# A change to a kernel

A Trainium2 kernel in raw Bass. Each change is traced through the code before it is run; then its result is given, and at the end why.

## The inputs

From the reference program:

~~~python
kernel_name = 'mk_prb_d1_jaxref_r8_9ae71d'
_drawn_inputs = setup_inputs
def setup_inputs(seed: int=0):
    np.random.seed(seed)
    _w = jnp.asarray
    def _L0_attn_setup():
        import jax, jax.numpy as jnp
        import numpy as np
        IN_DIM = 128
        OUT_DIM = 128
        key = jax.random.key(seed)
        ks = jax.random.split(key, 7)
        B, S = (4, 256)
        x = jax.random.normal(ks[0], (B, S, IN_DIM), dtype=jnp.float32)
        s = 1.0 / np.sqrt(IN_DIM)
        Wk = jax.random.uniform(ks[1], (OUT_DIM, IN_DIM), minval=-s, maxval=s, dtype=jnp.float32)
        Wq = jax.random.uniform(ks[2], (OUT_DIM, IN_DIM), minval=-s, maxval=s, dtype=jnp.float32)
        Wv = jax.random.uniform(ks[3], (OUT_DIM, IN_DIM), minval=-s, maxval=s, dtype=jnp.float32)
        bk = jax.random.uniform(ks[4], (OUT_DIM,), minval=-s, maxval=s, dtype=jnp.float32)
        bq = jax.random.uniform(ks[5], (OUT_DIM,), minval=-s, maxval=s, dtype=jnp.float32)
        bv = jax.random.uniform(ks[6], (OUT_DIM,), minval=-s, maxval=s, dtype=jnp.float32)
        return {'x': x, 'Wk': Wk, 'bk': bk, 'Wq': Wq, 'bq': bq, 'Wv': Wv, 'bv': bv}
    _L0_attn_in = _L0_attn_setup()
    def _L0_ffn_setup():
        import jax, jax.numpy as jnp
        import numpy as np
        D_MODEL = 128
        D_HIDDEN = 512
        NUM_BANKS = 16
        NUM_SELECTED = 2
        key = jax.random.key(seed)
        ks = jax.random.split(key, 7)
        s = 0.02
        return {'tensor': jax.random.normal(ks[0], (4, 128, D_MODEL), dtype=jnp.float32), 'Wr': jax.random.normal(ks[1], (D_MODEL, NUM_BANKS), dtype=jnp.float32) * s, 'br': jnp.zeros((NUM_BANKS,), dtype=jnp.float32), 'W1': jax.random.normal(ks[2], (NUM_BANKS, D_MODEL, D_HIDDEN), dtype=jnp.float32) * s, 'b1': jnp.zeros((NUM_BANKS, D_HIDDEN), dtype=jnp.float32), 'W2': jax.random.normal(ks[3], (NUM_BANKS, D_HIDDEN, D_MODEL), dtype=jnp.float32) * s, 'b2': jnp.zeros((NUM_BANKS, D_MODEL), dtype=jnp.float32)}
    _L0_ffn_in = _L0_ffn_setup()
    _d = {'L0_attn_x': _L0_attn_in['x'], 'L0_attn_Wk': _L0_attn_in['Wk'], 'L0_attn_bk': _L0_attn_in['bk'], 'L0_attn_Wq': _L0_attn_in['Wq'], 'L0_attn_bq': _L0_attn_in['bq'], 'L0_attn_Wv': _L0_attn_in['Wv'], 'L0_attn_bv': _L0_attn_in['bv'], 'L0_ffn_Wr': _L0_ffn_in['Wr'], 'L0_ffn_br': _L0_ffn_in['br'], 'L0_ffn_W1': _L0_ffn_in['W1'], 'L0_ffn_b1': _L0_ffn_in['b1'], 'L0_ffn_W2': _L0_ffn_in['W2'], 'L0_ffn_b2': _L0_ffn_in['b2']}
    _x0 = _d['L0_attn_x']
    _d['L0_attn_x'] = jax.random.normal(jax.random.fold_in(jax.random.key(seed), 1), (2, 1024, 128), dtype=_x0.dtype)
    del _x0
    return _d
def setup_inputs(seed=0):
    import zlib
    import numpy as np
    out = dict(_drawn_inputs(seed))
    spreads = {'L0_ffn_br': (0.0, 0.617), 'L0_ffn_b1': (0.0, 0.8), 'L0_ffn_b2': (0.0, 0.621)}
    factors = {'L0_attn_bk': 64.0,
     'L0_attn_bq': 30.672,
     'L0_ffn_Wr': 3.811,
     'L0_ffn_W1': 7.095,
     'L0_ffn_W2': 5.466,
     'L0_attn_Wq': 3.09}
    for name, (base, spread) in spreads.items():
        noise = np.random.default_rng([zlib.crc32(name.encode()), seed]).standard_normal(out[name].shape)
        drawn = base * np.exp(spread * noise) if base else spread * noise
        out[name] = jnp.asarray(drawn.astype(out[name].dtype))
    for name, factor in factors.items():
        out[name] = (out[name] * factor).astype(out[name].dtype)
    return out
~~~

## The kernel

This version passes the check below. Parts that the changes do not touch are left out, as marked.

~~~python
from contextlib import ExitStack
import concourse.bass as bass
from concourse import mybir
ALU = mybir.AluOpType
ACT = mybir.ActivationFunctionType
AX = mybir.AxisListType
F32 = mybir.dt.float32
F16 = mybir.dt.float16
BF16 = mybir.dt.bfloat16
I32 = mybir.dt.int32
P = 128
HUGE = 3.0e38
def attention_and_top2_experts(nc, x, Wk, bk, Wq, bq, Wv, bv, Wr, br, W1, b1, W2, b2, out):
    B, S, D = x.shape
    E = Wr.shape[1]
    HID = W1.shape[2]
    K = 2
    NT = B * S // P
    TB = S // P
    NCH = HID // P
    TILES = K * NT + E - 1
    EPS = 1e-5
    SCALE = float(D) ** -0.5
    G = 4
    NG = NT // G
    assert D == P and HID == NCH * P
    ROW = 2 * D + 4
    W1_HI, W1_LO, KIT_AT = 0, HID, 2 * HID
    W2_HI, W2_LO, SEL, B2F = 0, HID, 2 * HID, (2 * HID + P) // 2
    CF = B2F + D
    KIT = 2 * (CF + 1)
    EW = KIT_AT + KIT
    RAW = 6
    WG = 2
    NST, NHB, NYB = 6, 3, 6
    XG = 12
    NXG = -(-TILES // XG)
    NYL = 8
    TYL = NT // NYL
    WARM_UP = 14
    LATE = 2
    slots_dram = nc.dram_tensor("slots_dram", (P * TILES, ROW // 2), I32).ap()
    pairs_dram = nc.dram_tensor("pairs_dram", (NT * P * K, D), F32).ap()
    with ExitStack() as ctx:
        def sb(name, shape, dt):
            return ctx.enter_context(nc.sbuf_tensor(name, shape, dt))
        def sem(name):
            return ctx.enter_context(nc.semaphore(name))
        xin = sb("xin", [P, NT, D], F32)
        xn = sb("xn", [P, NT, D], F32)
        xT = sb("xT", [P, NT * P], F32)
        qT = sb("qT", [P, NT * P], F32)
        kT = sb("kT", [P, NT * P], F32)
        v = sb("v", [P, NT, D], F32)
        wts = sb("wts", [P, E, EW], F16)
        raw = sb("raw", [P, RAW, 2, HID], F32)
        probsT0 = sb("probsT0", [P, 2, G * P], F32)
        wr = sb("wr", [P, E], F32)
        brb = sb("brb", [P, E], F32)
        bqk = sb("bqk", [P, 2], F32)
        bvb = sb("bvb", [P, D], F32)
        b1rows = sb("b1rows", [P, HID], F32)
        b1parts = [sb(f"b1parts{n}", [P, HID], F16) for n in range(2)]
        stats = sb("stats", [P, NT, 6], F32)
        mv = sb("mv", [P, NT, 2], F32)
        std = sb("std", [P, NT], F32)
        rstd = sb("rstd", [P, NT], F32)
        epsc = sb("epsc", [P, 1], F32)
        ident = sb("ident", [P, P], F32)
        ident16 = sb("ident16", [P, P], F16)
        causal = sb("causal", [P, S], BF16)
        before = sb("before", [P, P], F16)
        ones16 = sb("ones16", [P, P], F16)
        ones = sb("ones", [P, P], F32)
        tileno = sb("tileno", [P, 1], F32)
        scratch_i = sb("scratch_i", [P, 1], I32)
        past = sb("past", [P, E], F32)
        blank = sb("blank", [P, ROW // 2], I32)
        chosen = sb("chosen", [P, E, NT], F16)
        best = sb("best", [P, K, NT], F32)
        pick = sb("pick", [P, NT], F32)
        exsum = sb("exsum", [P, NT], F32)
        gap = sb("gap", [P, NT], F32)
        posk = sb("posk", [P, K, NT], F32)
        posi = sb("posi", [P, K, NT], I32)
        posr = sb("posr", [P, K, NT], I32)
        slotrow = sb("slotrow", [P, K, NT], I32)
        cnt = sb("cnt", [P, E], I32)
        ntile = sb("ntile", [P, E], I32)
        ntilef = sb("ntilef", [P, E], F32)
        cum = sb("cum", [P, E], F32)
        start = sb("start", [P, E], F32)
        expertf = sb("expertf", [P, 1], F32)
        expert = sb("expert", [P, 1], I32)
        sumsq = sb("sumsq", [P, E], F32)
        b1sum = sb("b1sum", [P, E], F32)
        expo = sb("expo", [P, E], I32)
        expo2 = sb("expo2", [P, E], I32)
        pw = sb("pw", [P, E], I32)
        wscale = sb("wscale", [P, E], F32)
        b1s = sb("b1s", [P, 1], F32)
# ... lines 102 to 105 left out
        rinv = sb("rinv", [P, NT], F32)
        slot_space = sb("slot_space", [P, TILES * ROW], F16)
        slots = slot_space[:, :].rearrange("p (t c) -> p t c", t=TILES)
        rows = slot_space[:, 0:K * NT * ROW].rearrange("p (k t c) -> p k t c", k=K, t=NT)
        stage_w, hid_w, xslot_w, ybuf_w = NST * KIT, NHB * 2 * HID, 3 * 2 * D, NYB * 2 * D
        space = sb("space", [P, stage_w + ybuf_w], F16)
        stage = space[:, 0:stage_w].rearrange("p (s c) -> p s c", s=NST)
        ybuf = space[:, stage_w:stage_w + ybuf_w].bitcast(F32).rearrange("p (s d) -> p s d", s=NYB)
        taken = [0]
        def early(n, parts=P):
            a = 2 * taken[0]
            taken[0] += n
            assert 2 * taken[0] <= stage_w + ybuf_w
            return space[0:parts, a:a + 2 * n].bitcast(F32)
        def per_expert(n=1):
            return early(n * E * NT).rearrange("p (e t) -> p e t", t=NT)
        wqkv = early(3 * D).rearrange("p (n d) -> p n d", n=3)
        wqkvT = early(3 * D).rearrange("p (n d) -> p n d", n=3)
        b1cols = early(E * NCH).rearrange("p (e c) -> p e c", e=E)
        b1sq = early(E * NCH).rearrange("p (e c) -> p e c", e=E)
        rev, keep = per_expert(), per_expert()
        lg, lg2, hit, ex, incl, pos = (per_expert() for _ in range(6))
        oh = early(K * E * NT).rearrange("p (k e t) -> p k e t", k=K, e=E)
        hid = xT[:, 0:hid_w // 2].bitcast(F16).rearrange("p (s a h) -> p s a h", s=NHB, a=2)
        xslot = xT[:, hid_w // 2:(hid_w + xslot_w) // 2].bitcast(F16).rearrange("p (s c) -> p s c", s=3)
        probsT = [probsT0, xT[:, 0:2 * G * P].rearrange("p (a n) -> p a n", a=2)]
        probs = xn[:, :, :].rearrange("p t d -> p (t d)").rearrange("p (a n) -> p a n", a=2)
        pairs = raw[:, 0:4, :, :].rearrange("p r w h -> p (r w h)").rearrange(
            "p (t k d) -> p t k d", k=K, d=D)
        slots_f = slot_space[:, :].bitcast(F32).rearrange("p (t c) -> p t c", t=TILES)
        rows_f = slot_space[:, 0:K * NT * ROW].bitcast(F32).rearrange("p (k t c) -> p k t c", k=K, t=NT)
        slots_i = slot_space[:, :].bitcast(I32).rearrange(
            "p (t c) -> p t c", t=TILES)
        rows_i = slot_space[:, 0:K * NT * ROW].bitcast(I32).rearrange(
            "p (k t c) -> p k t c", k=K, t=NT)
        wts_f = wts[:, :, :].rearrange("p e c -> p (e c)").bitcast(F32).rearrange("p (e c) -> p e c", e=E)
        stage_f = space[:, 0:stage_w].bitcast(F32).rearrange(
            "p (s c) -> p s c", s=NST)
        wts_i = wts[:, :, :].rearrange("p e c -> p (e c)").bitcast(I32).rearrange("p (e c) -> p e c", e=E)
        stage_i = space[:, 0:stage_w].bitcast(I32).rearrange("p (s c) -> p s c", s=NST)
        pS = [ctx.enter_context(nc.psum_tensor(f"pS{n}", [P, 1024], F32)) for n in range(2)]
        pT = [ctx.enter_context(nc.psum_tensor(f"pT{n}", [P, 512], F32)) for n in range(2)]
        pO = [ctx.enter_context(nc.psum_tensor(f"pO{n}", [P, 512], F32)) for n in range(2)]
        def pA(n):
            return pS[n % 4 // 2][:, 512 * (n % 2):512 * (n % 2) + 512]
        x_in = [sem(f"x_in{g}") for g in range(NG)]
        router_in = sem("router_in")
        proj_in = sem("proj_in")
        b1cols_in = sem("b1cols_in")
        bias_in = sem("bias_in")
        b2_in = sem("b2_in")
        w_in = [sem(f"w_in{n}") for n in range(E // 2)]
        blank_sent = sem("blank_sent")
        rows_sent = sem("rows_sent")
        slots_in = [sem(f"slots_in{n}") for n in range(NXG)]
        staged = [sem(f"staged{n}") for n in range(NST)]
        y_sent = [sem(f"y_sent{n}") for n in range(NYB)]
        pairs_in = [sem(f"pairs_in{n}") for n in range(NYL)]
        out_sent = sem("out_sent")
        ident_made = sem("ident_made")
        blank_made = sem("blank_made")
        consts = sem("consts")
        pool_step = sem("pool_step")
        dve_step = sem("dve_step")
        wT_done = sem("wT_done")
        wT_copied = sem("wT_copied")
        var_done = sem("var_done")
# ... lines 173 to 176 left out
        hi_rows = sem("hi_rows")
        lo_rows = sem("lo_rows")
        rows_done = sem("rows_done")
        logits_done = sem("logits_done")
        chosen_done = sem("chosen_done")
# ... lines 182 to 200 left out
        max_done = sem("max_done")
        exp_done = sem("exp_done")
# ... lines 203 to 223 left out
        def high_part(e):
            return wts[:, e, 0:4 * HID].rearrange("p (w a h) -> p w a h", w=2, a=2)[:, :, 0, :]
        def low_part(e):
            return wts[:, e, 0:4 * HID].rearrange("p (w a h) -> p w a h", w=2, a=2)[:, :, 1, :]
        block = ctx.enter_context(nc.Block())
        def groups_until(t):
            return sum(-(-(u % TB + 1) // G) for u in range(t))
        SQUARES = {3: (6,), 4: (7,), 5: (8,), 6: (9,), 8: (10,), 9: (11,), 11: (12,), 12: (13,)}
        SCALES = {-1: (0, 1, 2), 5: (3,), 7: (4,), 10: (5,)}
        HIGH = {0: (2,), 1: (3,), 2: (4,), 3: (5,), 5: (6,), 6: (7,), 7: (8,), 8: (9,)}
        LOW = {0: (0,), 1: (1,), 2: (2,), 3: (3,), 4: (4,), 5: (5,), 7: (6,), 8: (7,), 9: (8,), 11: (9,)}
        B1_AT = 11
        POOL_HIGH = (0, 1, 10, 11, 13, 15)
        SCALES_LATE, GROUPS_LATE = 2, (6, 7)
        HIGH_LATE = {3: (12,), 5: (14,)}
        POOL_HIGH_LATE = {2: 4, 4: 5}
        LOW_LATE = {5: (12,), 6: (13,), 7: (14,), 8: (15,)}
        B1_HIGH_LATE, B1_LOW_LATE, B1_SECOND = 3, 4, WG * GROUPS_LATE[0]
        def sums_bank(g):
            if g in GROUPS_LATE:
                return pT[SCALES_LATE % 2]
            return pO[[t for t in SCALES if g in SCALES[t]][0] % 2]
        @block.sync
        def _(sp):
            def load_x(g):
                sp.dma_start(xin[:, G * g:G * g + G, :], x_v[:, G * g:G * g + G, :]).then_inc(x_in[g], 16)
            load_x(0)
            load_x(1)
            sp.dma_start(wr[:, :], Wr).then_inc(router_in, 16)
            load_x(2)
            sp.dma_start(brb[:, :], br.rearrange("(a e) -> a e", a=1).broadcast_to([P, E])).then_inc(router_in, 16)
            load_x(3)
            for n, w in enumerate((Wq, Wk, Wv)):
                sp.dma_start(wqkv[:, n, :], w).then_inc(proj_in, 16)
            sp.dma_start(bqk[:, 0:1], bq.rearrange("(p a) -> p a", a=1)).then_inc(proj_in, 16)
            sp.dma_start(bqk[:, 1:2], bk.rearrange("(p a) -> p a", a=1)).then_inc(proj_in, 16)
            def load_weights(n):
                if 2 * n >= RAW:
                    sp.wait_ge(wlo_done, 2 * n - RAW + 2)
                r = 2 * n % RAW
                sp.dma_start(raw[:, r:r + 2, 0, :], w1_v[:, 2 * n:2 * n + 2, :]).then_inc(w_in[n], 16)
                sp.dma_start(raw[:, r:r + 2, 1, :], w2_v[:, 2 * n:2 * n + 2, :]).then_inc(w_in[n], 16)
            load_weights(0)
            sp.dma_start(b1cols[:, :, :], b1.rearrange("e (p c) -> p e c", p=P)).then_inc(b1cols_in, 16)
            load_weights(1)
            load_weights(2)
            sp.dma_start(bvb[:, :], bv.rearrange("(a d) -> a d", a=1).broadcast_to([P, D])).then_inc(bias_in, 16)
            sp.wait_ge(blank_made, 1)
            for at in (0, 32):
                sp.dma_start(b1rows[at:at + E, :], b1).then_inc(bias_in, 16)
            sp.dma_start(slots_v, blank[:, None, :].broadcast_to([P, TILES, ROW // 2])).then_inc(blank_sent, 16)
            sp.dma_start(wts_f[:, :, KIT_AT // 2 + B2F:KIT_AT // 2 + B2F + D],
                         b2.rearrange("(a e) d -> a e d", a=1).broadcast_to([P, E, D])).then_inc(b2_in, 16)
            for n in range(RAW // 2, E // 2 - 2):
                load_weights(n)
            def load_kit(j):
                e = nc.s_assert_within(
                    sp.value_load(expert[j:j + 1, 0:1]), 0, min(j, E - 1),
                    skip_runtime_bounds_check_because="every expert has a tile")
                if j < E:
                    sp.wait_ge(wlo_done, j + 1)
                if j >= NST:
                    sp.wait_ge(y_done, j - NST + 1)
                sp.dma_start(stage_i[:, j % NST, :],
                             wts_i[:, bass.ds(e, 1), KIT_AT // 2:EW // 2].rearrange("p a c -> p (a c)")).then_inc(staged[j % NST], 16)
            sp.wait_ge(expert_done, 1)
            sp.wait_ge(b2_in, 16)
            for j in range(NST):
                load_kit(j)
            load_weights(E // 2 - 2)
            sp.wait_ge(rows_sent, 16 * K * NT)
            for n in range(NXG):
                a, z = XG * n, min(XG * n + XG, TILES)
                sp.dma_start(slots_i[:, a:z, :], slots_v[:, a:z, :]).then_inc(slots_in[n], 16)
                if n == 0:
                    load_weights(E // 2 - 1)
            for j in range(NST, TILES):
                load_kit(j)
            for n in range(NYB):
                sp.wait_ge(y_sent[n], 16 * len(range(n, TILES, NYB)))
            for n in range(NYL):
                sp.dma_start(pairs[:, TYL * n:TYL * n + TYL, :, :],
                             pairs_v[:, TYL * n:TYL * n + TYL, :, :]).then_inc(pairs_in[n], 16)
            for n in range(NYL):
                sp.wait_ge(res_done, n + 1)
                sp.dma_start(out_v[:, TYL * n:TYL * n + TYL, :], xin[:, TYL * n:TYL * n + TYL, :]).then_inc(out_sent, 16)
            sp.wait_ge(out_sent, 16 * NYL)
        @block.gpsimd
        def _(pool):
            made = [0]
            def step(ins):
                made[0] += 1
                ins.then_inc(pool_step, 1)
                pool.wait_ge(pool_step, made[0])
# ... lines 318 to 322 left out
            pool.memset(wscale[:, :], 0.0)
            step(pool.memset(blank[:, :].bitcast(F32), 0.0))
            pool.iota(blank[:, D:D + 1], pattern=[[0, 1]], base=1 << 20,
                      channel_multiplier=0).then_inc(blank_made, 1)
            pool.memset(before[:, :], 1.0)
            for e in range(E):
                pool.memset(rev[:, e, :], float(E - e))
# ... lines 330 to 349 left out
            def rows_lo(g):
                here = slice(G * g, G * g + G)
                pool.wait_ge(hi_rows, g + 1)
                pool.tensor_tensor(rows[:, 0, here, D:2 * D], xn[:, here, :], rows[:, 0, here, 0:D],
                                   ALU.subtract).then_inc(lo_rows, 1)
            for half in range(2):
                rows_lo(half)
                step(pool.affine_select(out=sel, in_=sel, compare_op=ALU.not_equal, fill=1.0,
                                        base=-32 * half, pattern=[[-1, E], [0, P]], channel_multiplier=1))
            for g in range(2, NG):
                rows_lo(g)
            def high(n):
                e = POOL_HIGH[n]
                pool.wait_ge(scale_done, e // WG + 1)
                pool.tensor_tensor(high_part(e), raw[:, e % RAW, :, :],
                                   wscale[:, e:e + 1, None].broadcast_to([P, 2, HID]), ALU.mult).then_inc(whi_pool, 1)
            pool.wait_ge(bias_in, 16 * 3)
            for g in range(NG):
                pool.wait_ge(xn_done, g + 1)
                here = slice(G * g, G * g + G)
                pool.tensor_tensor(xin[:, here, :], xin[:, here, :], bvb[:, None, :].broadcast_to([P, G, D]),
                                   ALU.add).then_inc(xbv_done, 1)
            for n in range(2):
                high(n)
            pool.wait_ge(blank_sent, 16)
            pool.wait_ge(rows_done, 1)
            pool.wait_ge(slotrow_done, 1)
            for t in range(NT):
                for k in range(K):
                    pool.indirect_dma_start(slots_dram, bass.IndirectOffsetOnAxis(ap=slotrow[:, k, t:t + 1], axis=0),
                                            rows_i[:, k, t, :], None).then_inc(rows_sent, 16)
            high(2)
            high(3)
            for n in range(NXG):
                pool.wait_ge(slots_in[n], 16)
            for j in range(TILES):
                if j in POOL_HIGH_LATE:
                    high(POOL_HIGH_LATE[j])
                pool.wait_ge(y_gated, j + 1)
                pool.indirect_dma_start(pairs_dram, bass.IndirectOffsetOnAxis(ap=slots_i[:, j, D:D + 1], axis=0),
                                        ybuf[:, j % NYB, :], None, bounds_check=NT * P * K - 1,
                                        oob_is_err=False).then_inc(y_sent[j % NYB], 16)
        @block.scalar
        def _(act):
            act.wait_ge(ident_made, 1)
            def std_of(g):
                act.wait_ge(var_done, g + 1)
                nc.scalar.activation(std[:, G * g:G * g + G], mv[:, G * g:G * g + G, 1], ACT.Sqrt,
                                     bias=epsc[:, :]).then_inc(std_done, 1)
            def xT_copy(g):
                act.wait_ge(xT_done, g + 1)
                nc.scalar.copy(xT[:, G * P * g:G * P * (g + 1)], pT[g % 2][:, :]).then_inc(xT_copied, 1)
            def rows_hi(g):
                act.wait_ge(xn_done, g + 1)
                nc.scalar.copy(rows[:, 0, G * g:G * g + G, 0:D], xn[:, G * g:G * g + G, :]).then_inc(hi_rows, 1)
            for g in range(NG):
                std_of(g)
                if g == 0:
                    act.wait_ge(wT_done, 1)
                    nc.scalar.copy(wqkvT[:, :, :],
                                   pO[1][:, 0:3 * D].rearrange("p (n d) -> p n d", n=3)).then_inc(wT_copied, 1)
                if g:
                    xT_copy(g - 1)
                    rows_hi(g - 1)
            xT_copy(NG - 1)
            rows_hi(NG - 1)
            def squares(e):
                act.wait_ge(w_in[e // 2], 32)
                nc.scalar.activation(low_part(e), raw[:, e % RAW, :, :], ACT.Square, scale=16.0,
                                     accum_out=sumsq[:, e:e + 1]).then_inc(sq_done, 1)
            squares(0)
            squares(1)
            act.wait_ge(proj_in, 16 * 5)
            for g in range(NG):
                for n, to in enumerate((qT, kT)):
                    act.wait_ge(proj_done, 3 * g + n + 1)
                    nc.scalar.activation(to[:, G * P * g:G * P * (g + 1)], pA(3 * g + n), ACT.Identity,
                                         bias=bqk[:, n:n + 1]).then_inc(proj_copied, 1)
                act.wait_ge(proj_done, 3 * g + 3)
                nc.scalar.copy(v[:, G * g:G * g + G, :],
                               pA(3 * g + 2).rearrange("p (t d) -> p t d", t=G)).then_inc(proj_copied, 1)
                squares(2 + g)
                if g == 1:
                    act.wait_ge(gap_done, 1)
                    nc.scalar.activation(ex[:, :, :], ex[:, :, :], ACT.Exp)
                    nc.scalar.activation(gap[:, :], gap[:, :], ACT.Exp).then_inc(ex_done, 1)
            def high(e):
                act.wait_ge(scale_done, e // WG + 1)
                nc.scalar.activation(high_part(e), raw[:, e % RAW, :, :], ACT.Copy,
                                     scale=wscale[:, e:e + 1]).then_inc(whi_act, 1)
            def softmax(t):
                n = (t % TB + 1) * P
                act.wait_ge(max_done, t + 1)
                if t >= 2:
                    act.wait_ge(pt_done, groups_until(t - 1))
                nc.scalar.activation(probs[:, t % 2, 0:n], pS[t % 2][:, 0:n], ACT.Exp, bias=negm[:, t:t + 1],
                                     scale=-1.0, accum_out=rsum[:, t:t + 1]).then_inc(exp_done, 1)
            def probsT_copy(t):
                u = groups_until(t)
                n = min(t % TB + 1, G) * P
                act.wait_ge(pt_done, u + 1)
                if t >= 2:
                    act.wait_ge(o_done, t - 1)
                nc.scalar.copy(probsT[t % 2][:, 0, 0:n], pT[0][:, 0:n]).then_inc(pt_act, 1)
            def b1_high(n):
                act.wait_ge(b1s_done, n + 1)
                nc.scalar.activation(b1parts[n][0:32 + E, :], b1rows[0:32 + E, :], ACT.Copy,
                                     scale=b1s[0:32 + E, :]).then_inc(b1hi_done, 1)
# ... lines 458 to 468 left out
                    for e in HIGH.get(t, ()):
                        high(e)
                    if t == B1_AT + 1:
                        b1_high(0)
            attention(0, NT - LATE)
            def xs_copy(j):
                act.wait_ge(xs_done, j + 1)
                if j >= 3:
                    act.wait_ge(l1_done, j - 2)
                nc.scalar.copy(xslot[:, j % 3, :], pT[j % 2][:, :].bitcast(F16)[:, 0:2 * D]).then_inc(xs_copied, 1)
            def gated(r):
                act.wait_ge(y_done, r + 1)
                act.wait_ge(slots_in[r // XG], 16)
                nc.scalar.activation(ybuf[:, r % NYB, :], ybuf[:, r % NYB, :], ACT.Copy,
                                     scale=slots_f[:, r, D + 1:D + 2]).then_inc(y_gated, 1)
            xs_copy(0)
            xs_copy(1)
            squares(14)
            squares(15)
            for j in range(TILES):
                act.wait_ge(l1_done, j + 1)
                if j >= NHB:
                    act.wait_ge(l2_done, j - NHB + 1)
                nc.scalar.activation(hid[:, j % NHB, 0, :], pA(j), ACT.Relu).then_inc(hi_done, 1)
                if j + 2 < TILES:
                    xs_copy(j + 2)
                for e in HIGH_LATE.get(j, ()):
# ... lines 496 to 498 left out
                if j >= 3:
                    gated(j - 3)
            for r in range(TILES - 3, TILES):
                gated(r)
            attention(NT - LATE, NT)
        @block.vector
        def _(dve):
            made = [0]
            def step(ins):
                made[0] += 1
                ins.then_inc(dve_step, 1)
                dve.wait_ge(dve_step, made[0])
            def moments(g):
                dve.wait_ge(x_in[g], 16)
                for t in range(G * g, G * g + G):
                    ins = dve.bn_stats(stats[:, t, :], xin[:, t, :])
                step(ins)
                for t in range(G * g, G * g + G):
                    ins = dve.bn_aggr(mv[:, t, :], stats[:, t, :])
                ins.then_inc(var_done, 1)
            def normalise(g):
                dve.wait_ge(std_done, g + 1)
                step(dve.reciprocal(rstd[:, G * g:G * g + G], std[:, G * g:G * g + G]))
                for t in range(G * g, G * g + G):
                    ins = dve.tensor_scalar(xn[:, t, :], xin[:, t, :], mv[:, t, 0:1], rstd[:, t:t + 1],
                                            ALU.subtract, ALU.mult)
                ins.then_inc(xn_done, 1)
            def b1_norms():
                dve.wait_ge(b1cols_in, 16)
                step(dve.tensor_tensor(b1sq[:, :, :], b1cols[:, :, :], b1cols[:, :, :], ALU.mult))
                step(dve.tensor_reduce(b1sum[:, :], b1sq[:, :, :], AX.X, ALU.add))
                dve.tensor_scalar(b1sum[:, :], b1sum[:, :], 2.0 ** -120, None, ALU.max).then_inc(b1sum_done, 1)
            def scales(g, z):
                s = slice(WG * g, WG * z)
                dve.wait_ge(sums_done, z)
                step(dve.tensor_scalar(expo[:, s], sums_bank(g)[:, s].bitcast(I32), 1, None, ALU.logical_shift_right))
                step(dve.tensor_scalar(expo2[:, s], expo[:, s], float(127 << 22), None, ALU.add))
                step(dve.tensor_scalar(pw[:, s], expo2[:, s], 0xFF << 23, None, ALU.bitwise_and))
                dve.tensor_scalar(wscale[:, s].bitcast(I32), pw[:, s], -1.0, float((254 + 13) << 23), ALU.mult,
                                  ALU.add).then_inc(scale_done, z - g)
                dve.scalar_tensor_tensor(out=wts_f[:, s, KIT_AT // 2 + CF], in0=pw[:, s].bitcast(F32),
                                         scalar=2.0 ** -26, in1=pw[:, s].bitcast(F32),
                                         op0=ALU.mult, op1=ALU.mult)
            moments(0)
            for g in range(NG):
                if g + 1 < NG:
                    moments(g + 1)
                normalise(g)
            b1_norms()
            dve.wait_ge(router_in, 32)
            dve.wait_ge(consts, 1)
            dve.wait_ge(logits_done, NG)
            def over_tiles(a):
                return a[:, :, None].broadcast_to([P, E, NT])
            def over_experts(a):
                return a[:, None, :].broadcast_to([P, E, NT])
            def by_token(a):
                return a.rearrange("p e t -> p t e")
            step(dve.tensor_tensor(lg[:, :, :], pO[0][:, 0:NT * E].rearrange("p (t e) -> p e t", e=E),
                                   over_tiles(brb[:, :]), ALU.add))
            step(dve.tensor_reduce(best[:, 0, :], by_token(lg[:, :, :]), AX.X, ALU.max))
            for k, logits in enumerate((lg, lg2)):
                step(dve.tensor_tensor(hit[:, :, :], logits[:, :, :], over_experts(best[:, k, :]), ALU.is_equal))
                step(dve.tensor_tensor(hit[:, :, :], hit[:, :, :], rev[:, :, :], ALU.mult))
                step(dve.tensor_reduce(pick[:, :], by_token(hit[:, :, :]), AX.X, ALU.max))
                step(dve.tensor_tensor(oh[:, k, :, :], rev[:, :, :], over_experts(pick[:, :]), ALU.is_equal))
                if k == 0:
                    step(dve.scalar_tensor_tensor(out=lg2[:, :, :], in0=oh[:, 0, :, :], scalar=-HUGE,
                                                  in1=lg[:, :, :], op0=ALU.mult, op1=ALU.add))
                    step(dve.tensor_reduce(best[:, 1, :], by_token(lg2[:, :, :]), AX.X, ALU.max))
            dve.tensor_tensor(chosen[:, :, :], oh[:, 0, :, :], oh[:, 1, :, :], ALU.add).then_inc(chosen_done, 1)
            dve.tensor_tensor(ex[:, :, :], lg[:, :, :], over_experts(best[:, 0, :]), ALU.subtract)
            dve.tensor_tensor(gap[:, :], best[:, 1, :], best[:, 0, :], ALU.subtract).then_inc(gap_done, 1)
            dve.wait_ge(lo_rows, NG)
            dve.tensor_copy(rows[:, 1, :, 0:2 * D], rows[:, 0, :, 0:2 * D]).then_inc(rows_done, 1)
            scales(0, 1)
            dve.wait_ge(ranks_done, 1)
            rank = pO[0][:, 0:E * NT]
            total = pO[0][:, E * NT:2 * E * NT]
            def flat(a):
                return a.rearrange("p e t -> p (e t)")
            step(dve.tensor_tensor_scan(flat(incl[:, :, :]), flat(keep[:, :, :]), total, 0.0, ALU.mult, ALU.add))
            step(dve.tensor_tensor(flat(pos[:, :, :]), flat(incl[:, :, :]), total, ALU.subtract))
            step(dve.tensor_tensor(flat(pos[:, :, :]), flat(pos[:, :, :]), rank, ALU.add))
            step(dve.tensor_scalar(cnt[:, :], incl[:, :, NT - 1], 1.0, float(P - 1), ALU.max, ALU.add))
            step(dve.tensor_scalar(ntile[:, :], cnt[:, :], P.bit_length() - 1, None, ALU.logical_shift_right))
            step(dve.tensor_copy(ntilef[:, :], ntile[:, :]))
# ... lines 586 to 589 left out
            step(dve.tensor_tensor(oh[:, :, :, :], oh[:, :, :, :],
                                   pos[:, None, :, :].broadcast_to([P, K, E, NT]), ALU.mult))
            step(dve.tensor_reduce(posk[:, :, :], oh[:, :, :, :].rearrange("p k e t -> p k t e"), AX.X, ALU.add))
            step(dve.tensor_copy(posi[:, :, :], posk[:, :, :]))
            dve.tensor_scalar(posr[:, :, :], posi[:, :, :], P.bit_length() - 1, None, ALU.logical_shift_right)
            step(dve.tensor_scalar(posi[:, :, :], posi[:, :, :], P - 1, None, ALU.bitwise_and))
            dve.wait_ge(ex_done, 1)
            step(dve.tensor_reduce(exsum[:, :], by_token(ex[:, :, :]), AX.X, ALU.add))
            step(dve.reciprocal(rows_f[:, 0, :, D + 1], exsum[:, :]))
            dve.tensor_tensor(rows_f[:, 1, :, D + 1], rows_f[:, 0, :, D + 1], gap[:, :], ALU.mult)
            dve.scalar_tensor_tensor(out=slotrow[:, :, :], in0=posi[:, :, :], scalar=float(TILES),
                                     in1=posr[:, :, :], op0=ALU.mult, op1=ALU.add).then_inc(slotrow_done, 1)
            def low(e):
                if e in POOL_HIGH:
                    dve.wait_ge(whi_pool, POOL_HIGH.index(e) + 1)
                else:
                    dve.wait_ge(whi_act, sum(a not in POOL_HIGH for a in range(e + 1)))
                dve.wait_ge(scale_done, e // WG + 1)
                dve.scalar_tensor_tensor(out=low_part(e), in0=raw[:, e % RAW, :, :], scalar=wscale[:, e:e + 1],
                                         in1=high_part(e), op0=ALU.mult, op1=ALU.subtract).then_inc(wlo_done, 1)
            def row_max(t):
                n = (t % TB + 1) * P
                dve.wait_ge(s_done, t + 1)
                dve.tensor_tensor_reduce(out=pS[t % 2][:, 0:n], in0=pS[t % 2][:, 0:n], in1=causal[:, S - n:],
                                         scale=-SCALE, scalar=HUGE, op0=ALU.add, op1=ALU.min,
                                         accum_out=negm[:, t:t + 1]).then_inc(max_done, 1)
            def probsT_copy(t):
                if t % TB + 1 > G:
                    n = (t % TB + 1 - G) * P
                    dve.wait_ge(pt_done, groups_until(t) + 2)
                    if t >= 2:
                        dve.wait_ge(o_done, t - 1)
                    dve.tensor_copy(probsT[t % 2][:, 1, 0:n], pT[1][:, 0:n]).then_inc(pt_dve, 1)
            def inverse_sum(t):
                dve.wait_ge(exp_done, t + 1)
                dve.reciprocal(rinv[:, t:t + 1], rsum[:, t:t + 1]).then_inc(rinv_done, 1)
            def attended(t):
                dve.wait_ge(rinv_done, t + 1)
                dve.wait_ge(o_done, t + 1)
                dve.wait_ge(xbv_done, t // G + 1)
                dve.scalar_tensor_tensor(out=xin[:, t, :], in0=pO[t % 2][:, 0:D], scalar=rinv[:, t:t + 1],
                                         in1=xin[:, t, :], op0=ALU.mult, op1=ALU.add).then_inc(o_read, 1)
            def b1_factors(groups):
                dve.wait_ge(consts, 2)
                dve.wait_ge(scale_done, groups)
                step(dve.tensor_tensor(b1tmp[0:32 + E, :], wscale[0:32 + E, :], diag[0:32 + E, :], ALU.mult))
                dve.tensor_reduce(b1s[0:32 + E, :], b1tmp[0:32 + E, :], AX.X, ALU.add).then_inc(b1s_done, 1)
            def experts_of_tiles():
                step(dve.tensor_scalar(past[:, :], cum[:, :], tileno[:, :], None, ALU.is_le))
                step(dve.tensor_reduce(expertf[:, :], past[:, :], AX.X, ALU.add))
                dve.tensor_scalar(expert[:, :], expertf[:, :], float(E - 1), None, ALU.min).then_inc(expert_done, 1)
            def b1_low(n):
                dve.wait_ge(b1hi_done, n + 1)
                dve.scalar_tensor_tensor(out=b1parts[n][32:32 + E, :], in0=b1rows[32:32 + E, :],
                                         scalar=b1s[32:32 + E, :], in1=b1parts[n][32:32 + E, :], op0=ALU.mult,
                                         op1=ALU.subtract).then_inc(b1_done, 1)
            def attention(a, z):
                row_max(a)
                row_max(a + 1)
                probsT_copy(a)
                for t in range(a, z):
                    if t + 2 < z:
                        row_max(t + 2)
                    if t == 0:
                        scales(1, 3)
                        experts_of_tiles()
                    for g in SCALES.get(t, ()):
                        scales(g, g + 1)
                    inverse_sum(t)
                    if t + 1 < z:
                        probsT_copy(t + 1)
                    if t > a:
                        attended(t - 1)
                    for e in LOW.get(t, ()):
                        low(e)
                    if t == B1_AT:
                        b1_factors(GROUPS_LATE[0])
                    if t == B1_AT + 2:
                        b1_low(0)
# ... lines 669 to 673 left out
            def y_of(j):
                dve.wait_ge(l2_done, j + 1)
                dve.wait_ge(staged[j % NST], 16 * (j // NST + 1))
                if j >= NYB:
                    dve.wait_ge(y_sent[j % NYB], 16 * (j // NYB))
                dve.scalar_tensor_tensor(out=ybuf[:, j % NYB, :], in0=pO[j % 2][:, 0:D],
                                         scalar=stage_f[:, j % NST, CF:CF + 1],
                                         in1=stage_f[:, j % NST, B2F:B2F + D],
                                         op0=ALU.mult, op1=ALU.add).then_inc(y_done, 1)
            for j in range(TILES):
                if j == SCALES_LATE:
                    scales(GROUPS_LATE[0], GROUPS_LATE[-1] + 1)
                    b1_factors(GROUPS_LATE[-1] + 1)
                dve.wait_ge(hi_done, j + 1)
                dve.scalar_tensor_tensor(out=hid[:, j % NHB, 1, :], in0=pA(j), scalar=0.0,
                                         in1=hid[:, j % NHB, 0, :], op0=ALU.max,
                                         op1=ALU.subtract).then_inc(lo_done, 1)
                if j >= 2:
# ... lines 692 to 711 left out
        def _(pe):
            pe.wait_ge(ident_made, 1)
            def weight_sums(g, z):
                pe.wait_ge(sq_done, WG * z)
                if g:
                    pe.wait_ge(scale_done, g)
                s = slice(WG * g, WG * z)
                pe.matmul(sums_bank(g)[:, s], ones[:, :], sumsq[:, s], start=True, stop=False)
                pe.matmul(sums_bank(g)[:, s], ones[:, :], b1sum[:, s], start=False, stop=True).then_inc(sums_done, z - g)
            def x_transposes(g):
                pe.wait_ge(xn_done, g + 1)
                if g >= 2:
                    pe.wait_ge(xT_copied, g - 1)
                for i in range(G):
                    ins = pe.transpose(pT[g % 2][:, i * P:(i + 1) * P], xn[:, G * g + i, :], ident[:, :])
                ins.then_inc(xT_done, 1)
            def router(g):
                pe.wait_ge(xT_copied, g + 1)
                for t in range(G * g, G * g + G):
                    ins = pe.matmul(pO[0][:, t * E:(t + 1) * E], xT[:, t * P:(t + 1) * P], wr[:, :],
                                    start=True, stop=True)
                ins.then_inc(logits_done, 1)
            def keep_busy(n):
                for _ in range(n):
                    pe.matmul(pA(0)[:, 0:P], ident[:, :], ident[:, :], start=True, stop=True)
# ... lines 737 to 775 left out
            def scores(t):
# ... lines 777 to 779 left out
                if t >= NT - LATE:
                    pe.wait_ge(lo_done, TILES - NT + 1 + t)
                if t == 0:
                    pe.wait_ge(proj_copied, 3 * NG)
                at = t // TB * S
                for a in range(0, n, 512):
# ... lines 786 to 789 left out
            def probs_transposes(t):
                pe.wait_ge(exp_done, t + 1)
                if t >= 1:
                    pe.wait_ge(pt_act, t)
                    second = sum(u % TB + 1 > G for u in range(t))
                    if second:
                        pe.wait_ge(pt_dve, second)
                for a in range(0, t % TB + 1, G):
                    for j in range(a, min(a + G, t % TB + 1)):
                        ins = pe.transpose(pT[a // G][:, (j - a) * P:(j - a + 1) * P],
                                           probs[:, t % 2, j * P:(j + 1) * P], ident[:, :])
                    ins.then_inc(pt_done, 1)
            def attend(t):
# ... lines 803 to 808 left out
                if t >= NT - LATE:
                    pe.wait_ge(y_done, TILES)
                if t == 0:
                    pe.wait_ge(slotrow_done, 1)
# ... lines 813 to 818 left out
            def attend_after(a, z):
                probs_transposes(a)
                if a + 2 < z:
                    scores(a + 2)
                for t in range(a, z):
                    if t + 1 < z:
                        probs_transposes(t + 1)
                    for g in SCALES.get(t, ()):
                        pe.wait_ge(o_read, t - 1)
                        weight_sums(g, g + 1)
                    if t + 3 < z:
                        scores(t + 3)
                    attend(t)
            scores(0)
            scores(1)
            weight_sums(1, 3)
            attend_after(0, NT - LATE)
            def slot_transposes(j):
                if j % XG == 0:
                    pe.wait_ge(slots_in[j // XG], 16)
                if j < 2:
                    pe.wait_ge(pt_act, NT - LATE)
                if j == SCALES_LATE + 2:
                    pe.wait_ge(scale_done, GROUPS_LATE[-1] + 1)
                to = pT[j % 2][:, :].bitcast(F16)
                pe.transpose(to[:, 0:D], slots[:, j, 0:D], ident16[:, :])
                pe.transpose(to[:, D:2 * D], slots[:, j, D:2 * D], ident16[:, :]).then_inc(xs_done, 1)
            def expert_of(j):
                return nc.s_assert_within(
                    pe.value_load(expert[j:j + 1, 0:1]), 0, min(j, E - 1),
                    skip_runtime_bounds_check_because="every expert has a tile")
            def result(r, c):
                s = stage[:, r % NST, :]
                y = pO[r % 2][:, 0:D]
                h_hi, h_lo = hid[:, r % NHB, 0, c * P:(c + 1) * P], hid[:, r % NHB, 1, c * P:(c + 1) * P]
                w_hi, w_lo = s[:, W2_HI + c * P:W2_HI + (c + 1) * P], s[:, W2_LO + c * P:W2_LO + (c + 1) * P]
                pe.matmul(y, h_hi, w_hi, start=(c == 0), stop=False)
                pe.matmul(y, h_hi, w_lo, start=False, stop=False)
                return pe.matmul(y, h_lo, w_hi, start=False, stop=(c == NCH - 1))
            def result_waits(r):
                pe.wait_ge(lo_done, r + 1)
                if r >= 2:
                    pe.wait_ge(y_done, r - 1)
            def hidden(j, e, r):
                pe.wait_ge(xs_copied, j + 1)
                pe.wait_ge(staged[j % NST], 16 * (j // NST + 1))
                if j == SCALES_LATE:
                    weight_sums(GROUPS_LATE[0], GROUPS_LATE[-1] + 1)
# ... lines 867 to 870 left out
                for c in range(NCH):
                    pe.matmul(bank[:, c * P:(c + 1) * P], b1parts[j >= B1_SECOND][:, c:HID:NCH],
                              stage[:, j % NST, SEL:SEL + P], start=(c == 0), stop=False, skip_group_check=True)
                after = None
                for c in range(NCH):
# ... lines 876 to 912 left out
_INS = ["L0_attn_x", "L0_attn_Wk", "L0_attn_bk", "L0_attn_Wq", "L0_attn_bq", "L0_attn_Wv", "L0_attn_bv",
        "L0_ffn_Wr", "L0_ffn_br", "L0_ffn_W1", "L0_ffn_b1", "L0_ffn_W2", "L0_ffn_b2"]
def kernel(**inputs):
# ... lines 916 to 921 left out
    for name in _INS:
        a = np.ascontiguousarray(inputs[name])
        arrays[f"in_{name}"] = a
        args.append(nc.dram_tensor(f"in_{name}", a.shape, mb.dt.from_np(a.dtype), kind="ExternalInput").ap())
    out = nc.dram_tensor("out_0", inputs["L0_attn_x"].shape, F32, kind="ExternalOutput").ap()
# ... lines 927 to 930 left out
~~~

## The check

Each version is built for the chip and then run in the instruction-level simulator with its race detector on. The run must end, and the outputs must be finite and agree with the reference within bounds. A version can fail by a data race, a semaphore race, a deadlock, NaN or inf, wrong values, a read of memory that it has not written, or a refusal by the build. The simulator fills memory that was never written with NaN and refuses most reads of bytes that still belong to an earlier tile. The race detector takes semaphore waits and drains, with what follows from them, as order. Queue order serves between TensorE's matmuls and transposes, except in the row-tile case below; on another engine it does not order a compute instruction's write after an earlier compute instruction's read, whatever the distance. It also counts as data races, when nothing orders them, two engines on one PSUM bank and 32-partition quadrant, reads included; two matmuls from different row tiles of one tiling mode into one bank and quadrant; and two Pool instructions in which different Q7 cores both read or both write the same 16 partitions, the cores being counted from each operand's start partition. A wait on an engine's compute instruction covers its earlier compute instructions. Most reads of SBUF or PSUM bytes last written under another tensor's name are refused, padding included.

## Change 1, to the kernel above

~~~diff
--- before.py
+++ after.py
@@ -32,9 +32,8 @@
     EW = KIT_AT + KIT
     RAW = 6
     WG = 2
-    NST, NHB, NYB = 6, 3, 6
-    XG = 12
-    NXG = -(-TILES // XG)
+    NST, NHB, NYB = 7, 3, 6
+    XG = [0, 4, 16, 32, TILES]
     NYL = 8
     TYL = NT // NYL
     WARM_UP = 14
@@ -58,10 +57,8 @@
         wr = sb("wr", [P, E], F32)
         brb = sb("brb", [P, E], F32)
         bqk = sb("bqk", [P, 2], F32)
-        bvb = sb("bvb", [P, D], F32)
         b1rows = sb("b1rows", [P, HID], F32)
         b1parts = [sb(f"b1parts{n}", [P, HID], F16) for n in range(2)]
-        stats = sb("stats", [P, NT, 6], F32)
         mv = sb("mv", [P, NT, 2], F32)
         std = sb("std", [P, NT], F32)
         rstd = sb("rstd", [P, NT], F32)
@@ -69,21 +66,13 @@
         ident = sb("ident", [P, P], F32)
         ident16 = sb("ident16", [P, P], F16)
         causal = sb("causal", [P, S], BF16)
-        before = sb("before", [P, P], F16)
-        ones16 = sb("ones16", [P, P], F16)
         ones = sb("ones", [P, P], F32)
         tileno = sb("tileno", [P, 1], F32)
         scratch_i = sb("scratch_i", [P, 1], I32)
         past = sb("past", [P, E], F32)
-        blank = sb("blank", [P, ROW // 2], I32)
-        chosen = sb("chosen", [P, E, NT], F16)
         best = sb("best", [P, K, NT], F32)
         pick = sb("pick", [P, NT], F32)
-        exsum = sb("exsum", [P, NT], F32)
         gap = sb("gap", [P, NT], F32)
-        posk = sb("posk", [P, K, NT], F32)
-        posi = sb("posi", [P, K, NT], I32)
-        posr = sb("posr", [P, K, NT], I32)
         slotrow = sb("slotrow", [P, K, NT], I32)
         cnt = sb("cnt", [P, E], I32)
         ntile = sb("ntile", [P, E], I32)
@@ -119,6 +108,18 @@
             return space[0:parts, a:a + 2 * n].bitcast(F32)
         def per_expert(n=1):
             return early(n * E * NT).rearrange("p (e t) -> p e t", t=NT)
+        def early_f16(n):
+            return early(n // 2).bitcast(F16)
+        bvb = early(D)
+        stats = early(NT * 6).rearrange("p (t c) -> p t c", t=NT)
+        before = early_f16(P)
+        ones16 = early_f16(P)
+        blank = early(ROW // 2).bitcast(I32)
+        chosen = early_f16(E * NT).rearrange("p (e t) -> p e t", e=E)
+        exsum = early(NT)
+        posk = early(K * NT).rearrange("p (k t) -> p k t", k=K)
+        posi = early(K * NT).bitcast(I32).rearrange("p (k t) -> p k t", k=K)
+        posr = early(K * NT).bitcast(I32).rearrange("p (k t) -> p k t", k=K)
         wqkv = early(3 * D).rearrange("p (n d) -> p n d", n=3)
         wqkvT = early(3 * D).rearrange("p (n d) -> p n d", n=3)
         b1cols = early(E * NCH).rearrange("p (e c) -> p e c", e=E)
@@ -157,7 +158,7 @@
         w_in = [sem(f"w_in{n}") for n in range(E // 2)]
         blank_sent = sem("blank_sent")
         rows_sent = sem("rows_sent")
-        slots_in = [sem(f"slots_in{n}") for n in range(NXG)]
+        slots_in = [sem(f"slots_in{n}") for n in range(len(XG) - 1)]
         staged = [sem(f"staged{n}") for n in range(NST)]
         y_sent = [sem(f"y_sent{n}") for n in range(NYB)]
         pairs_in = [sem(f"pairs_in{n}") for n in range(NYL)]
@@ -288,12 +289,12 @@
                              wts_i[:, bass.ds(e, 1), KIT_AT // 2:EW // 2].rearrange("p a c -> p (a c)")).then_inc(staged[j % NST], 16)
             sp.wait_ge(expert_done, 1)
             sp.wait_ge(b2_in, 16)
+            sp.wait_ge(blank_sent, 16)
             for j in range(NST):
                 load_kit(j)
             load_weights(E // 2 - 2)
             sp.wait_ge(rows_sent, 16 * K * NT)
-            for n in range(NXG):
-                a, z = XG * n, min(XG * n + XG, TILES)
+            for n, (a, z) in enumerate(zip(XG, XG[1:])):
                 sp.dma_start(slots_i[:, a:z, :], slots_v[:, a:z, :]).then_inc(slots_in[n], 16)
                 if n == 0:
                     load_weights(E // 2 - 1)
@@ -372,19 +373,21 @@
             for n in range(2):
                 high(n)
             pool.wait_ge(blank_sent, 16)
-            pool.wait_ge(rows_done, 1)
+            pool.wait_ge(lo_rows, NG)
             pool.wait_ge(slotrow_done, 1)
-            for t in range(NT):
-                for k in range(K):
+            for k in range(K):
+                if k == 1:
+                    pool.wait_ge(rows_done, 1)
+                for t in range(NT):
                     pool.indirect_dma_start(slots_dram, bass.IndirectOffsetOnAxis(ap=slotrow[:, k, t:t + 1], axis=0),
                                             rows_i[:, k, t, :], None).then_inc(rows_sent, 16)
             high(2)
             high(3)
-            for n in range(NXG):
-                pool.wait_ge(slots_in[n], 16)
             for j in range(TILES):
                 if j in POOL_HIGH_LATE:
                     high(POOL_HIGH_LATE[j])
+                if j in XG:
+                    pool.wait_ge(slots_in[XG.index(j)], 16)
                 pool.wait_ge(y_gated, j + 1)
                 pool.indirect_dma_start(pairs_dram, bass.IndirectOffsetOnAxis(ap=slots_i[:, j, D:D + 1], axis=0),
                                         ybuf[:, j % NYB, :], None, bounds_check=NT * P * K - 1,
@@ -440,6 +443,8 @@
             def softmax(t):
                 n = (t % TB + 1) * P
                 act.wait_ge(max_done, t + 1)
+                if t == 0:
+                    act.wait_ge(lo_rows, NG)
                 if t >= 2:
                     act.wait_ge(pt_done, groups_until(t - 1))
                 nc.scalar.activation(probs[:, t % 2, 0:n], pS[t % 2][:, 0:n], ACT.Exp, bias=negm[:, t:t + 1],
@@ -478,7 +483,8 @@
                 nc.scalar.copy(xslot[:, j % 3, :], pT[j % 2][:, :].bitcast(F16)[:, 0:2 * D]).then_inc(xs_copied, 1)
             def gated(r):
                 act.wait_ge(y_done, r + 1)
-                act.wait_ge(slots_in[r // XG], 16)
+                if r in XG:
+                    act.wait_ge(slots_in[XG.index(r)], 16)
                 nc.scalar.activation(ybuf[:, r % NYB, :], ybuf[:, r % NYB, :], ACT.Copy,
                                      scale=slots_f[:, r, D + 1:D + 2]).then_inc(y_gated, 1)
             xs_copy(0)
@@ -569,8 +575,6 @@
             dve.tensor_tensor(chosen[:, :, :], oh[:, 0, :, :], oh[:, 1, :, :], ALU.add).then_inc(chosen_done, 1)
             dve.tensor_tensor(ex[:, :, :], lg[:, :, :], over_experts(best[:, 0, :]), ALU.subtract)
             dve.tensor_tensor(gap[:, :], best[:, 1, :], best[:, 0, :], ALU.subtract).then_inc(gap_done, 1)
-            dve.wait_ge(lo_rows, NG)
-            dve.tensor_copy(rows[:, 1, :, 0:2 * D], rows[:, 0, :, 0:2 * D]).then_inc(rows_done, 1)
             scales(0, 1)
             dve.wait_ge(ranks_done, 1)
             rank = pO[0][:, 0:E * NT]
@@ -653,6 +657,8 @@
                     if t == 0:
                         scales(1, 3)
                         experts_of_tiles()
+                        dve.wait_ge(lo_rows, NG)
+                        dve.tensor_copy(rows[:, 1, :, 0:2 * D], rows[:, 0, :, 0:2 * D]).then_inc(rows_done, 1)
                     for g in SCALES.get(t, ()):
                         scales(g, g + 1)
                     inverse_sum(t)
@@ -834,8 +840,8 @@
             weight_sums(1, 3)
             attend_after(0, NT - LATE)
             def slot_transposes(j):
-                if j % XG == 0:
-                    pe.wait_ge(slots_in[j // XG], 16)
+                if j in XG:
+                    pe.wait_ge(slots_in[XG.index(j)], 16)
                 if j < 2:
                     pe.wait_ge(pt_act, NT - LATE)
                 if j == SCALES_LATE + 2:
~~~

### Trace

1. The diff in order.
 - Constants: `NST` goes from 6 to 7. `XG` becomes `[0, 4, 16, 32, TILES]`, and `NXG` is gone.
 - Allocations: `bvb, stats, before, ones16, blank, chosen, exsum, posk, posi, posr` become `early` views of `space`, placed before `wqkv`.
 - `slots_in`: `len(XG) - 1` = 4 semaphores.
 - sync: a wait on `blank_sent` before the kit loads; slot loads by unequal chunks.
 - gpsimd: scatter waits on `lo_rows`, runs k outermost, and waits `rows_done` at k = 1; `slots_in` waits move into the tile loop.
 - scalar: `softmax(0)` waits `lo_rows`; `gated` waits by chunk.
 - vector: the copy into `rows[:, 1]` and its wait move from before `scales(0, 1)` to t = 0 of attention.
 - tensor: `slot_transposes` waits by chunk.

2. Sizes. NT = 16, E = 16, TILES = 2·16 + 15 = 47, ROW = 260. `B2F` = 576, `CF` = 704, `KIT` = 1410. `stage_w` = 9870, `ybuf_w` = 1536, so `space` holds 11406 fp16, or 22812 bytes, against 19992 before: 2820 more. The removed tensors are 512 + 384 + 256 + 256 + 520 + 512 + 64 + 128·3 = 2888 bytes. SBUF use falls by 68 bytes before padding.

3. Does `early` fit? The new views take 128 + 96 + 64 + 64 + 130 + 128 + 16 + 96 = 722 words. The old ones take 384·2 + 64·2 + 512 + 1536 + 512 = 3456. The total is 4178 words, or 8356 fp16, below 11406. It also lies below 9870, so no early view touches `ybuf`; the views sit in stage slots 0 to 5. `early_f16(256)` takes 128 words and gives 256 fp16 elements, as `chosen` needs. Starts are multiples of 4 bytes. All views carry the one tensor name `space`.

4. Can a kit load overwrite an early view still in use? Kit 0 covers fp16 0..1410, which holds `bvb`, `stats`, `before`, `ones16`, `blank`, `chosen` and most of the small ones.
 - `bvb` is last read by Pool's `xbv_done` adds. `load_kit(0)` waits `wlo_done` 1; `low(0)` waits `whi_pool` 1; that is `high(0)`, issued after the four adds. A wait on an instruction covers earlier ones, so this is ordered.
 - `blank` is read by the DMA to `slots_v`. Expert readiness says nothing of that DMA, but the new `sp.wait_ge(blank_sent, 16)` closes it with the full count the Trainium skill's DMA page asks for.
 - `stats`, `exsum`, `posk`, `posi`, `posr` are used on VectorE before `expert_done`, which covers them.
 - `chosen`, `before`, `ones16` feed the rank matmuls, whose bodies are partly unprinted; VectorE waits `ranks_done` before `expert_done`.

5. What of the older views, now shifted? `wqkvT` is read by projections; row maxima need `scores(0)`, which waits `proj_copied` 12. `ex` is read by ScalarE before `ex_done`, which VectorE waits. `wqkv` is read by TensorE's transposes before `wT_done`, which ScalarE waits, and `b1cols` is filled by a DMA and read by VectorE; the rest are VectorE's own or Pool constants. All precede `expert_done`.

6. First writes: Pool memsets `blank`, then iotas its column 128 after a `step`; sync waits `blank_made`. `bvb` is loaded by DMA and Pool waits `bias_in` 48. VectorE writes each small view before its reads, with `step` waits between.

7. `NST` = 7: kit 6 goes to slot 6 and waits `wlo_done` 7, `low(6)` at t = 7. Its weights come from `load_weights(3)`, earlier on sync, so no cycle. Kit 7 waits `wlo_done` 8 and `y_done` 1, then reuses slot 0 after `y_of(0)`. The last, j = 46, slot 4, waits `y_done` 40, which covers tile 39, the previous user. `staged[4]` then reaches 16·7, as `16 * (j // NST + 1)` expects. Kits 12 to 15 need `low(12..15)`, placed at tiles 5 to 8, so kits still precede their tiles.

8. The moved copy: was its old wait protecting anything? `probs` aliases `xn`, and Pool's `rows_lo` reads `xn`. Formerly `max_done` implied `lo_rows`. Now `softmax(0)` waits `lo_rows` 4 itself before writing. `rows_lo(g)` waits `hi_rows`, so ScalarE's own earlier reads of `xn` are covered as well. The next softmaxes issue after that wait.

9. Other Pool results formerly covered: SEL in the kits, written by `affine_select`. `expert_done` now comes before VectorE's `lo_rows` wait, but `wlo_done` 1 via `high(0)` covers it. `tileno` in `experts_of_tiles`: `row_max(2)` precedes it, needing `scores(2)`, after `probs_transposes(0)`, after `exp_done` 1, after `lo_rows` 4. Covered. `causal` in `row_max(0)` and `keep` in the scan now rest on `dve.wait_ge(consts, 1)`; where `consts` is incremented lies in left-out lines, so this remains open.

10. Scatter. For k = 0, Pool waits `lo_rows` 4 (hi halves follow through `hi_rows`) and `slotrow_done`, which covers the gate column `rows_f[:, 0, :, D + 1]` and the k = 1 one. For k = 1 it waits `rows_done`. VectorE's copy reads `rows[:, 0]` while the DMAs read it, and writes only `rows[:, 1]` columns 0..255: disjoint. There are still 32 DMAs, 512 counts, before sync overwrites `slot_space`. Destination rows are distinct, so the changed order has no effect.

11. Deadlock? Pool's k = 1 wait needs VectorE at t = 0, which needs `softmax(0)`, which needs `lo_rows` from Pool instructions already behind it. `scales(1, 3)` needs `weight_sums(1, 3)`, issued before `attend_after`. `high(2)` comes after scatter and `low(10)` follows later than t = 0. No cycle. `load_weights(7)` waits `wlo_done` 10, `low(9)` at t = 11, before the expert phase.

12. Chunk waits: starts 0, 4, 16, 32 map to indices 0..3; 47 is never a tile. Pool's j and `gated`'s r run 0..46 in order, so for j = 20 the wait at 16 stands. The tensor queue's calls to `slot_transposes` are partly unprinted, but its wait has the same form. Each semaphore gets one DMA.

13. The riskiest new access is kit 0 over `bvb` and `blank`, closed by `wlo_done` through `high(0)` and by the `blank_sent` wait; next is `probs` over `xn`, closed by the wait in `softmax`. The only remainder is the unprinted place of `consts`. The forecast is a pass.

Verdict before the run: it passes the check (chance of passing: 80 in 100).

### Result

The version passed the check.

## Why change 1 passed

A near version failed with a data race:

~~~text
RaceCondition: Single-core race (core 0)
WRITE(xn) without proper synchronization with prior op READ(xn) which is Pool instruction #47, but this WRITE is only synchronized with Pool instructions through #41.
Prior Instruction I-749 :  PL TensorTensor wait:S[hi_rows]>=1 out=[dt.float16@slot_space_set+128:[[12220, 128], [260, 4], [1, 128]]] in=[dt.float32@xn_set:[[2048, 128], [1, 512]], dt.float16@slot_space_set:[[12220, 128], [260, 4], [1, 128]]] op=AluOpType.subtract  update:S[lo_rows]++1
[cut]
~~~

From that version to this one (the hunks that bear on the fault; 5 others are left out):

~~~diff
--- before.py
+++ after.py
@@ -441,4 +444,6 @@
                 n = (t % TB + 1) * P
                 act.wait_ge(max_done, t + 1)
+                if t == 0:
+                    act.wait_ge(lo_rows, NG)
                 if t >= 2:
                     act.wait_ge(pt_done, groups_until(t - 1))
~~~

The easiest place to break was the pair `probs` and `xn`, which share bytes. In the kernel before the change VectorE ran `dve.wait_ge(lo_rows, NG)` before `row_max(0)`, so `max_done` told ScalarE that Pool's `rows_lo` reads of `xn` were finished. The change moves that wait to t = 0 of attention, after `row_max(0)` to `row_max(2)`. `max_done` 1 then carries no `lo_rows` order, and `softmax(0)` needs its own `act.wait_ge(lo_rows, NG)`.

The near version lacks this line, and its race shows that its `max_done` carried no `lo_rows` order either. Its message names a read of `xn` by a Pool TensorTensor with `S[hi_rows]>=1` and `update:S[lo_rows]++1`: that is `rows_lo(0)`, Pool #47, while the write is ordered only through #41. The writer is cut; it is likely `softmax(0)` writing `probs`. `lo_rows` 4 covers all four reads, and later softmaxes follow on the same queue after that wait.

The deciding rule comes from the check and the message: a write needs a semaphore path from an earlier read on another engine. The Trainium skill's overview likewise calls engines independent unless a semaphore stands between them. The views moved into `space` are a separate risk. `blank_sent` closes it for `blank`, and `wlo_done` through `high(0)` closes it for `bvb`; no run shown here tests either of them alone.

On a chip. No chip run of this version is shown, and a pass in the simulator leaves that open.

The trace in hindsight. Step 8 decided it: it asked what the moved wait had protected and closed it with the `lo_rows` wait in `softmax(0)`, which is the very line the near version lacks. Step 13 put kit 0 over `bvb` and `blank` ahead of that pair; no shown run tests the waits for that one alone. Step 4 for the rank matmuls, step 9 for the place of `consts` and step 11 for the place of `low(10)` rested on left-out lines. The pass settles, for the checker only, that `causal`, `keep` and the rank operands are ordered.

To carry over. When a semaphore wait moves later on one engine, list what other engines learned through that engine's later increments, above all writes into aliased buffers such as `probs` over `xn`, and check that each such writer now has its own path to the readers.
